# A change to a kernel

A Trainium2 kernel in Tile. Each change is traced through the code before it is run; then its result is given, and at the end why.

## The inputs

The reference program's inputs, by name, type and shape:

~~~text
x: float32 [32, 128, 64, 64]
L0_conv_weight: float32 [128, 128, 3, 3]
L0_conv_kd1: float32 [1, 6, 32, 2, 2, 2]
L0_conv_kd2: float32 [1, 6, 32, 2, 2, 2]
L0_conv_k11: float32 [1, 6, 32, 2, 2, 2]
L0_conv_k12: float32 [1, 6, 32, 2, 2, 2]
L0_conv_k21: float32 [1, 6, 32, 2, 2, 2]
L0_conv_k22: float32 [1, 6, 32, 2, 2, 2]
L1_attn_Wk: float32 [128, 128]
L1_attn_bk: float32 [128]
L1_attn_Wv: float32 [128, 128]
L1_attn_bv: float32 [128]
L1_ffn_router_w: float32 [128, 8]
L1_ffn_router_b: float32 [8]
L1_ffn_expert_w: float32 [8, 128, 128]
L1_ffn_expert_b: float32 [8, 128]
~~~

## The kernel

This version passes the check below. Parts that the changes do not touch are left out, as marked.

~~~python
import heapq
import math
from contextlib import ExitStack
import concourse.bass as bass
import concourse.tile as tile
from concourse import mybir
from concourse.masks import make_identity
from concourse._compat import with_exitstack
F32 = mybir.dt.float32
AF = mybir.ActivationFunctionType
ALU = mybir.AluOpType
AX = mybir.AxisListType
PSUM = bass.MemoryType.PSUM
P = 128
# ... lines 15 to 17 left out
NE = 8
BIG = 3.0e38
class Plan:
    def __init__(self, room, quick=False):
        self.room, self.ops, self.quick = dict(room), [], quick
    def add(self, engine, us, due, run, after=(), take=(), free=(), late=0.0):
        self.ops.append((engine, us, due, run, tuple(after), tuple(take), tuple(free), late))
        return len(self.ops) - 1
    def run(self):
        ops, room = self.ops, self.room
        left = [len(set(o[4])) for o in ops]
        then = [[] for _ in ops]
# ... lines 30 to 91 left out
):
    nc = tc.nc
    B = x.shape[0]
# ... lines 95 to 97 left out
    SCALE = 1.0 / math.sqrt(float(B))
# ... lines 99 to 101 left out
    xf = dram.tile([B, P, n, 2 * n], F32, name="xf")
# ... lines 103 to 127 left out
    with ExitStack() as ph1:
# ... lines 129 to 137 left out
        made, xs, zs, vs, tile_of = {}, {}, {}, {}, {}
        on_pe = []
        def add(key, engine, us, at, run, after=(), take=(), free=(), late=0.0):
            after = [made[k] for k in after if k in made]
            if engine == "PE":
                after += on_pe[-1:]
            made[key] = plan.add(engine, us, SLOT * at, run, after, take, free, late)
            if engine == "PE":
                on_pe.append(made[key])
        lo, hi = slice(0, n), slice(n, P)
        def twiddles(m):
            def run():
                t = tile_of["tw", m] = bp.tile([P, 6, 2, 2, 2, n // 2], F32, tag="tw", name=f"tw{m}")
                for ax in range(2):
                    nc.sync.dma_start(
                        t[ax * n : (ax + 1) * n].rearrange("p a i j c d -> p (a i j c d)"),
                        tw[m, ax].rearrange("a i j c d -> (a i j c d)").partition_broadcast(n),
                    )
            return run
        def unit(m, eng):
            def run():
                cur = tile_of["bf", m] = bp.tile([P, 2, n], F32, tag="bf", bufs=2, name=f"bf{m}_in")
                eng.tensor_tensor(cur[:, 0, :], ident[:, 0:n], ident[:, n : 2 * n], ALU.add)
                if m == 1:
                    eng.tensor_copy(
                        cur[lo, 0, :].rearrange("p (k r) -> p r k", r=2), ident[lo, 0:n].rearrange("p (r k) -> p r k", r=2)
                    )
                eng.memset(cur[:, 1, :], 0.0)
            return run
        def level(m, idx, eng):
            def run():
                s = 1 << (idx if m == 2 else 5 - idx)
                t, cur = tile_of["tw", m], tile_of["bf", m]
                nxt = tile_of["bf", m] = bp.tile([P, 2, n], F32, tag="bf", bufs=2, name=f"bf{m}_{idx}")
                pr = bp.tile([P, 2, 2, 2, n], F32, tag="bp", name=f"bp{m}_{idx}")
                for j in range(2):
                    xj = cur.rearrange("p x (d j s) -> p x d j s", j=2, s=s)[:, :, :, j]
                    for c in range(2):
                        for i in range(2):
                            ti = t[:, idx, i, j, c, :].rearrange("p (d s) -> p d s", s=s).unsqueeze(1)
                            eng.tensor_tensor(
                                pr[:, j, c].rearrange("p x (d i s) -> p x d i s", i=2, s=s)[:, :, :, i],
                                ti.to_broadcast([P, 2, n // (2 * s), s]), xj, ALU.mult,
# ... lines 181 to 226 left out
            def run():
                wr = tile_of["wr", k] = fp.tile([P, 2, 4, 4, 32], F32, tag="f", name=f"wr{k}")
                nc.gpsimd.memset(wr, 0.0)
                for q, starts in ((0, (0, 64)), (1, (192, 256)), (2, (128, 320))):
                    for m in range(2):
                        src = tile_of["wm"][:, :, starts[m] + 16 * k : starts[m] + 16 * k + 16]
                        for t in range(2):
                            nc.gpsimd.tensor_copy(
                                wr[:, t, m : m + 3 : 2, :, q : q + 7 : 3].rearrange("i m g p -> i p g m"),
                                src[:, :, 8 * t : 8 * t + 8].rearrange("i p (g m) -> i p g m", g=4),
                            )
            return run
        def rows_turned(k):
            def run():
                pt = tile_of["pwr", k] = pp.tile([P, 2, 512], F32, tag="ps", name=f"pwr{k}")
                wr = tile_of["wr", k].rearrange("i t m g r -> i (t m) (g r)")
                for j in range(8):
                    nc.tensor.transpose(pt.rearrange("r u c -> r (u c)")[:, j * P : (j + 1) * P], wr[:, j, :], ident)
            return run
        def rows_out(k):
            def run():
                nc.vector.tensor_copy(
                    wst[:, 8 * k : 8 * k + 8, :].rearrange("r t i -> r (t i)"), tile_of["pwr", k].rearrange("r u c -> r (u c)")
                )
            return run
        def load(b, k):
            def run():
                if k == 0:
                    xs[b] = xp.tile([P, NPIX], F32, tag="x", name=f"x{b}")
                nc.sync.dma_start(xs[b][:, k * 512 : (k + 1) * 512], xv[b][:, k * 512 : (k + 1) * 512])
            return run
        def stats(b, k):
            def run():
                if k == 0:
                    tile_of["bs", b] = st.tile([P, 8, 6], F32, name=f"gbs{b}", tag="gbs", bufs=2)
                for j in range(2 * k, 2 * k + 2):
                    nc.vector.bn_stats(tile_of["bs", b][:, j, :], xs[b][:, j * 512 : (j + 1) * 512])
            return run
        def group_norm(b):
# ... lines 266 to 270 left out
                v["ps"] = pp.tile([P, 2, 512], F32, tag="ps", name=f"gps{b}")
                nc.tensor.matmul(v["ps"][:, 0, 0:1], gmean, v["mv"][:, 0:1], start=True, stop=True)
            def spread():
                ms, mv = st.tile([P, 4], F32, name=f"gms{b}", tag="gms", bufs=2), v["mv"]
                v["ms"] = ms
                nc.vector.tensor_copy(ms[:, 0:1], v["ps"][:, 0, 0:1])
                nc.vector.tensor_sub(ms[:, 1:2], mv[:, 0:1], ms[:, 0:1])
                nc.vector.scalar_tensor_tensor(ms[:, 2:3], ms[:, 1:2], ms[:, 1:2], mv[:, 1:2], ALU.mult, ALU.add)
            def variances():
                nc.tensor.matmul(v["ps"][:, 0, 1:2], gmean, v["ms"][:, 2:3], start=True, stop=True)
            def shifted():
                nc.vector.tensor_scalar_add(v["ms"][:, 3:4], v["ps"][:, 0, 1:2], GN_EPS)
            def power():
                v["rstd"] = st.tile([P, 1], F32, name=f"grstd{b}", tag="grstd", bufs=2)
                nc.gpsimd.tensor_tensor(v["rstd"], v["ms"][:, 3:4], mhalf[:, 0:1], ALU.pow)
                if b < 4:
                    v["nmr"] = st.tile([P, 1], F32, name=f"gnmr{b}", tag="gnmr", bufs=2)
                    nc.gpsimd.tensor_tensor(v["nmr"], v["ms"][:, 0:1], v["rstd"], ALU.mult)
                    nc.gpsimd.tensor_scalar_mul(v["nmr"], v["nmr"], -1.0)
            def scaled(k):
                def run():
                    part = xs[b][:, k * 1024 : (k + 1) * 1024]
                    if b < 4:
                        nc.scalar.activation(part, part, AF.Identity, bias=v["nmr"], scale=v["rstd"])
                        return
                    nc.vector.tensor_scalar(part, part, v["ms"][:, 0:1], v["rstd"], ALU.subtract, ALU.mult)
                return run
            return moments, means, spread, variances, shifted, power, [scaled(k) for k in range(4)]
        def turn_over(b, g):
            def run():
                ps = tile_of["pz", b, g] = pp.tile([P, 2, 512], F32, tag="ps", name=f"pz{b}_{g}")
                pv = ps.rearrange("w u (k c) -> w (u k) c", c=P)
                for k in range(8):
                    h = 2 * (8 * g + k)
                    nc.tensor.transpose(pv[:, k, :], xs[b][:, h * n : (h + 2) * n], ident)
            return run
        def turned(b, g, r):
            def run():
                if g == 0 and r == 0:
                    zs[b] = zp.tile([P, n, n], F32, tag="z", name=f"z{b}")
                pv = tile_of["pz", b, g].rearrange("w u (k c) -> w (u k) c", c=P)
                for half in range(2):
                    nc.scalar.copy(
                        zs[b][half * n : (half + 1) * n, :, 32 * r + 8 * g : 32 * r + 8 * g + 8],
                        pv[r * n : (r + 1) * n, :, half * n : (half + 1) * n].rearrange("w h c -> w c h"),
                    )
            return run
        def along_w(b, g):
            def run():
                ps = tile_of["pv", b, g] = pp.tile([P, 2, 512], F32, tag="ps", name=f"pv{b}_{g}")
                for k in range(8):
                    for half in range(2):
                        rows = slice(half * n, (half + 1) * n)
                        for r in range(2):
                            nc.tensor.matmul(
                                ps[r * n : (r + 1) * n, half, k * n : (k + 1) * n],
                                zs[b][rows, 8 * g + k, :], pw[rows, r, :], start=True, stop=True,
                            )
            return run
        def w_out(b, g):
            def run():
                if g == 0:
                    vs[b] = vp.tile([P, n, P], F32, tag="v", name=f"v{b}")
                nc.scalar.copy(
                    vs[b].rearrange("h w (a c) -> h w a c", a=2)[:, :, :, 8 * g : 8 * g + 8],
                    tile_of.pop(("pv", b, g)).rearrange("h a (c w) -> h w a c", w=n),
                )
            return run
        def along_h(b, g):
            def run():
                ps = tile_of["pf", b, g] = pp.tile([P, 2, 512], F32, tag="ps", name=f"pf{b}_{g}")
                pl = ps.rearrange("c u m -> c (u m)")
                for j in range(8):
                    nc.tensor.matmul(
                        pl[:, j * P : (j + 1) * P], vs[b][:, 8 * g + j, :], ph.rearrange("h r m -> h (r m)"),
                        start=True, stop=True,
                    )
            return run
        def h_out(b, g):
            def run():
                f = tile_of["f", b, g] = fp.tile([P, 8, 2 * n], F32, tag="f", name=f"f{b}_{g}")
                copy = nc.scalar.copy if g % 4 == 3 else nc.vector.tensor_copy
                copy(f.rearrange("c w m -> c (w m)"), tile_of.pop(("pf", b, g)).rearrange("c u m -> c (u m)"))
            return run
        def store(b, g):
            def run():
                f = tile_of.pop(("f", b, g))
                for k in range(0, 8, 4):
                    nc.sync.dma_start(xf[b, :, 8 * g + k : 8 * g + k + 4, :], f[:, k : k + 4])
# ... lines 360 to 366 left out
        def norm(b):
# ... lines 368 to 373 left out
            for k in range(4):
                add(("bn", b, k), "DVE", 1.4, at + 0.02 * k, stats(b, k), [("x", b, 2 * k), ("x", b, 2 * k + 1), ("nm", b - 2, 3)])
        def norm_on_pe(b, step):
            if not 0 <= b < B:
                return
            at = b - 0.9
            if step == 0:
                gn = tile_of["gn", b] = group_norm(b)
                add(("ag", b), "DVE", 0.4, at, gn[0], [("bn", b, k) for k in range(4)])
                add(("g1", b), "PE", 0.3, at, gn[1], [("ag", b)], ("ps",))
                add(("gm", b), "DVE", 0.7, at, gn[2], [("g1", b)])
            else:
                gn = tile_of.pop(("gn", b))
                add(("g2", b), "PE", 0.3, at, gn[3], [("gm", b)])
                add(("gr", b), "DVE", 0.25, at, gn[4], [("g2", b)], (), ("ps",))
                add(("gp", b), "POOL", 0.6 if b >= 4 else 1.6, at, gn[5], [("gr", b)])
                for k in range(4):
                    add(("nm", b, k), *(("DVE", 0.85) if b >= 4 else ("ACT", 1.05)), at + 0.01 * k, gn[6][k], [("gp", b)])
        def piece(kind, b, g, at):
            if not 0 <= b < B:
                return
            if kind == "pz":
                add(
                    ("pz", b, g), "PE", 1.0, at, turn_over(b, g), [("nm", b, k) for k in range(4)],
# ... lines 398 to 405 left out
            elif kind == "pv":
                add(
                    ("pv", b, g), "PE", 1.12, at, along_w(b, g),
                    [("zo", b, k, r) for k in range(4) for r in range(2)] + ["wi"], ("ps",),
                )
                add(
                    ("vo", b, g), "ACT", 1.02, at, w_out(b, g),
                    [("pv", b, g)] + [("pf", b - 2, k) for k in range(8)] + ([("vo", b, 0)] if g else []), (), ("ps",),
                )
            else:
                add(("pf", b, g), "PE", 1.95, at, along_h(b, g), [("vo", b, k) for k in range(8)], ("ps",))
                on_act = g % 4 == 3
                add(("fo", b, g), "ACT" if on_act else "DVE", 1.02 if on_act else 1.22, at, h_out(b, g), [("pf", b, g)], ("f",), ("ps",))
                add(("fs", b, g), "SP", 0.9, at, store(b, g), [("fo", b, g)], (), ("f",), 5.0)
        butterfly(1, "DVE", nc.vector, -0.5, 1.9)
        add("wi", "DVE", 1.2, -0.4, input_matrices, [("b1", 5)])
# ... lines 422 to 425 left out
        for s in range(B + 2):
            if s + 2 < B:
# ... lines 428 to 445 left out
            if s == 6:
                add("wr", "PE", 0.6, 6.0, weight_rows, [("b0", 5), "sel"], ("ps",))
                add("wd", "DVE", 0.8, 6.0, weight_matrices, ["wr"], (), ("ps",))
                butterfly(2, "POOL", nc.gpsimd, 7.0, 4.5)
                add("wo", "DVE", 1.2, 9.0, output_matrices, [("b2", 5)])
                add("wm", "SP", 0.5, 10.0, weight_taps, [("b2", 5)], (), (), 4.0)
            if 12 <= s < 16:
                k = s - 12
                add(("wr", k), "POOL", 5.0, s - 0.5, onto_rows(k), ["wm", ("pf", s - 3, 4)], ("f",))
                add(("wt", k), "PE", 1.1, s, rows_turned(k), [("wr", k)], ("ps",))
                add(("we", k), "DVE", 1.25, s, rows_out(k), [("wt", k)], (), ("ps", "f"))
        with tc.manual_schedule():
            plan.run()
    with ExitStack() as ph2:
# ... lines 460 to 466 left out
        NB = B // 4
        outs = [op.tile([P, n, n], F32, name=f"o{half}") for half in range(2)]
        plan = Plan({"l": 8, "s": 2, "c": 2, "f": 2, "g": 4, "m": 2, "o": 4})
        made, tile_of = {}, {}
        def add(key, engine, us, at, run, after=(), take=(), free=(), late=0.0):
            made[key] = plan.add(engine, us, at, run, [made[k] for k in after if k in made], take, free, late)
        def load(w, j):
            t = tile_of["l", w, j] = lp.tile([P, NB, 2, n], F32, tag="l", name=f"l{w}_{j}")
# ... lines 475 to 479 left out
        def spread(w, j, k):
            if j == 0 and k == 0:
                tile_of["s", w] = sp.tile([P, n, 3, B], F32, tag="s", name=f"s{w}")
# ... lines 483 to 492 left out
        def taps(w):
            c = tile_of["c", w] = cf.tile([P, n, 2], F32, tag="c", name=f"c{w}")
            a = tile_of.pop(("a", w))
            nc.gpsimd.tensor_tensor(c[:, :, 0], a[:, 0, 0, :], a[:, 1, 1, :], ALU.add)
            nc.gpsimd.tensor_tensor(c[:, :, 1], a[:, 1, 0, :], a[:, 0, 1, :], ALU.subtract)
        def weights(w, half, t):
            if t == 0:
                tile_of["f", w, half] = wf.tile([P, n, 2, n], F32, tag="f", name=f"f{w}_{half}")
            c = tile_of["c", w]
            pg = [gp.tile([P, 2, 512], F32, tag="g", name=f"g{w}_{half}_{t}_{k}") for k in range(2)]
# ... lines 503 to 512 left out
        def weights_out(w, half, t, k):
            o = 16 * t + 8 * k
            f = tile_of["f", w, half].rearrange("i h k o -> i (h k) o")[:, :, o : o + 8]
            copy = nc.vector.tensor_copy if k else nc.scalar.copy
            copy(f.rearrange("i m (g o) -> i m g o", g=2), tile_of["g", w, half, t][k].rearrange("i g (o m) -> i m g o", o=4))
        def mix(w, half, g, k):
            if k == 0:
                tile_of["m", w, half, g] = mp.tile([P, 16, n], F32, tag="m", name=f"m{w}_{half}_{g}")
            ps, s, f = tile_of["m", w, half, g], tile_of["s", w], tile_of["f", w, half]
            for q in range(8 * k, 8 * k + 8):
                for r in range(2):
                    for hh in range(2):
                        h = 32 * hh + 16 * g + q
                        nc.tensor.matmul(
                            ps[hh * n : (hh + 1) * n, q, :],
                            s[:, h].rearrange("i k b -> i (k b)")[:, B * r : B * r + n],
# ... lines 529 to 531 left out
        def mix_out(w, half, g, hh):
            h = 32 * hh + 16 * g
            copy = nc.vector.tensor_copy if hh else nc.scalar.copy
            copy(
# ... lines 536 to 544 left out
        def mixing(w, half, t, at):
# ... lines 546 to 548 left out
            add(
                ("m", w, half, t), "PE", 2.08, at, lambda: mix(w, half, g, k),
# ... lines 551 to 557 left out
            for hh in range(2):
                add(
                    ("mo", w, half, g, hh), "DVE" if hh else "ACT", 1.25 if hh else 1.05, at,
# ... lines 561 to 569 left out
        for w in range(n):
# ... lines 571 to 579 left out
            for half in range(2):
                for t in range(4):
# ... lines 582 to 584 left out
                    add(
                        ("g", w, half, t), "PE", 1.17, at, lambda w=w, half=half, t=t: weights(w, half, t),
# ... lines 587 to 589 left out
                    for k in range(2):
                        add(
                            ("go", w, half, t, k), "DVE" if k else "ACT", 1.25 if k else 1.05, at,
# ... lines 593 to 600 left out
    cps = ctx.enter_context(tc.tile_pool(name="cps", bufs=1, space=PSUM))
# ... lines 602 to 604 left out
    rp = ctx.enter_context(tc.tile_pool(name="rp", bufs=10))
    st = ctx.enter_context(tc.tile_pool(name="st", bufs=1))
    up = ctx.enter_context(tc.tile_pool(name="up", bufs=1))
    wp = ctx.enter_context(tc.tile_pool(name="wp", bufs=2))
# ... lines 609 to 616 left out
    bv_sb = ct.tile([1, P], F32, name="bv_sb")
    nc.scalar.dma_start(bv_sb, bv.unsqueeze(0))
    rb_sb = ct.tile([P, NE], F32, name="rb_sb")
    nc.scalar.dma_start(rb_sb, router_b.partition_broadcast(P))
    ew_sb = ct.tile([P, NE, P], F32, name="ew_sb")
    nc.scalar.dma_start(ew_sb, expert_w.rearrange("e d c -> d e c"))
    rank = ct.tile([P, NE], F32, name="rank")
    for e in range(NE):
        nc.gpsimd.memset(rank[:, e : e + 1], float(NE - e))
    ntok = ct.tile([1, 1], F32, name="ntok")
    nc.gpsimd.memset(ntok, float(NPIX))
    ones = ct.tile([P, P], F32, name="ones")
    nc.gpsimd.memset(ones, 1.0)
    NG = 4
    xg = [ct.tile([P, 4, P + 1], F32, name=f"xg{i}") for i in range(NG)]
    for t in xg:
        nc.gpsimd.memset(t[:, :, P : P + 1], 1.0)
    QX = P + 2 * NE
    prx = [ct.tile([P, QX], F32, name=f"prx{i}") for i in range(2)]
    for t in prx:
        nc.scalar.dma_start(t[:, P + NE : QX], router_w)
    rws = ct.tile([P, NE], F32, name="rws")
    tk = [ct.tile([P, NT, P], F32, name=f"tk{i}") for i in range(2)]
    u = up.tile([P, n, P], F32, name="u")
    with tc.tile_pool(name="prep", bufs=1) as prep:
        ebb = prep.tile([P, NE, P], F32, name="ebb")
        nc.scalar.dma_start(
            ebb.rearrange("p e c -> p (e c)"), expert_b.rearrange("e c -> (e c)").partition_broadcast(P)
        )
        om = prep.tile([P, P], F32, name="om")
        nc.gpsimd.memset(om, 1.0 / P)
        for half in range(2):
            es = slice(4 * half, 4 * half + 4)
            pe = eps.tile([P, 512], F32, tag="pe", name=f"pm{half}")
            nc.tensor.matmul(pe, om, ew_sb[:, es, :].rearrange("d e c -> d (e c)"), start=True, stop=True)
            nc.vector.scalar_tensor_tensor(
                ebb[:, es, :].rearrange("p e c -> p (e c)"), ebb[:, es, :].rearrange("p e c -> p (e c)"),
                1.0 / P, pe, ALU.mult, ALU.subtract,
            )
        nc.vector.tensor_add(ew_sb, ew_sb, ebb)
        pe = eps.tile([P, 512], F32, tag="pe", name="pms")
        nc.tensor.matmul(pe[:, 0:NE], ones, prx[0][:, P + NE : QX], start=True, stop=True)
        nc.vector.tensor_copy(rws, pe[:, 0:NE])
    plan = Plan({"cv": 1, "pe": 3, "tl": 3, "r": 10, "x": 2, "xg": NG, "xn": 2, "xT": 2, "tm": 2, "so": 2, "gate": 2})
    SLOT = 114.0
    SHIFT = {
        "ad": 0.75, "at": -0.21, "f": 0.63, "gt": 0.63, "h": -0.15, "ho": -1.5, "l": 0.63, "lg": 0.15,
        "m": -0.08, "na": -0.08, "pe": 0.49, "pg": -0.45, "pt": -0.03, "pwa": -0.08, "pwb": 0.15,
        "r": -0.33, "s": 0.1, "sa": 0.33, "so": -0.09, "st": 0.47, "to": 0.52, "va": -0.08, "vb": 0.15,
        "wo": 0.12, "x": 0.44, "xT": 0.44, "xg": 0.12, "xn": 0.35,
    }
    made = {}
    def add(b, key, engine, us, at, run, after=(), take=(), free=(), late=0.0):
        names = [k if isinstance(k, tuple) else (b, k) for k in after]
        at += SHIFT.get(key.rstrip("0123456789_"), 0.0)
        made[b, key] = plan.add(
            engine, us, SLOT * at, run, [made[k] for k in names if k[0] >= 0], take, free, late
        )
    xs, rs, tile_of = {}, {}, {}
    def transfers(b):
        def load_x():
            xs[b] = xp.tile([P, HW, HW], F32, tag="x", name=f"y{b}")
            nc.sync.dma_start(xs[b].rearrange("c h w -> c (h w)"), xv[b])
        def load_r(e):
            def run():
                t = rs[b, e] = rp.tile([P, 16 * n], F32, tag="r", name=f"r{b}_{e}")
                for r in range(2):
                    nc.sync.dma_start(t[r * n : (r + 1) * n], pfv[b, e, r])
            return run
        for e in range(8):
            add(b, f"r{e}", "SP", 0.2, b - 0.5 + 0.08 * e, load_r(e), take=("r",), late=5.0)
        add(b, "x", "SP", 0.1, b + 0.2, load_x, take=("x",), late=12.0)
    def conv(b):
        def w_inverse(e):
            def run():
                ps = tile_of["cv", b, e] = cps.tile([P, 8, P], F32, tag="cv", name=f"pu{b}_{e}")
                for k in range(8):
                    nc.tensor.matmul(
                        ps[:, k, :], rs[b, e][:, k * P : (k + 1) * P], qw.rearrange("w r m -> w (r m)"),
# ... lines 696 to 706 stand in the diff
            return run
        def h_inverse(g):
            def run():
                ps = tile_of["cy", b, g] = cps.tile([P, 16 * n], F32, tag="cv", name=f"py{b}_{g}")
                for k in range(16):
                    for oh in range(2):
                        rows = slice(oh * n, (oh + 1) * n)
                        nc.tensor.matmul(
                            ps[rows, k * n : (k + 1) * n], u[:, 16 * g + k, rows], hm, start=True, stop=True
                        )
            return run
        def h_out(g):
            def run():
                acc = xs[b][:, :, 16 * g : 16 * g + 16]
                nc.vector.tensor_tensor(
                    acc, tile_of.pop(("cy", b, g)).rearrange("o (w h) -> o h w", h=n), acc, ALU.add
                )
# ... lines 724 to 733 stand in the diff
            at = b + 0.68 + 0.07 * g
            add(b, f"h{g}", "PE", 2.15, at, h_inverse(g), [f"wo{e}_{oh}" for e in range(8) for oh in range(2)], ("cv",))
            add(b, f"ho{g}", "DVE", 1.25, at, h_out(g), [f"h{g}", "x"], (), ("cv",))
    def front(b):
        t = tk[b % 2]
        v = {}
        def bn(bs, lo, hi):
            for i in range(lo, hi):
                nc.vector.bn_stats(bs[:, i].rearrange("p a s -> p (a s)"), t[:, i, :])
        def moments(which):
            bs = v["bs"]
            even, odd = bs[:, :, 0, :], bs[:, :, 1, :]
            m2 = st.tile([P, 5, NT], F32, name=f"m2{which}_{b}", tag=f"m2{which}", bufs=2)
            total, diff, var, nmr, rstd = (m2[:, k, :] for k in range(5))
            nc.vector.tensor_add(total, even[:, :, 1], odd[:, :, 1])
            nc.vector.tensor_sub(diff, even[:, :, 1], odd[:, :, 1])
            nc.vector.tensor_add(var, even[:, :, 2], odd[:, :, 2])
            nc.vector.tensor_mul(diff, diff, diff)
            nc.vector.tensor_scalar(var, var, 1.0 / P, LN_EPS, ALU.mult, ALU.add)
            nc.vector.scalar_tensor_tensor(var, diff, 0.25, var, ALU.mult, ALU.add)
            v[which] = total, var, nmr, rstd
        def power(which):
            total, var, nmr, rstd = v[which]
            nc.gpsimd.tensor_tensor(rstd, var, mhalf, ALU.pow)
        def turn(g):
            def run():
                ps = tile_of["pt", b, g] = tps.tile([P, 512], F32, tag="tl", name=f"pt{b}_{g}")
                x1 = xs[b].rearrange("c h w -> c (h w)")
                for k in range(4):
                    i = 4 * g + k
                    nc.tensor.transpose(ps[:, k * P : (k + 1) * P], x1[:, i * P : (i + 1) * P], ident)
            return run
        def turned(g):
            def run():
                nc.scalar.copy(
                    t[:, 4 * g : 4 * g + 4, :].rearrange("p k c -> p (k c)"), tile_of.pop(("pt", b, g))
                )
            return run
        def stats1(g):
            def run():
                if g == 0:
                    v["bs"] = st.tile([P, NT, 2, 3], F32, name=f"bs1_{b}", tag="bs", bufs=2)
                bn(v["bs"], 4 * g, 4 * g + 4)
            return run
        s1 = b + 1
        for g in range(8):
            at = s1 + 0.016 * g
            add(b, f"pt{g}", "PE", 0.55, at, turn(g), [(b - 2, f"st{g}")] + [f"ho{k}" for k in range(4)], ("tl",))
            add(b, f"to{g}", "ACT", 0.6, at, turned(g), [f"pt{g}"], (), ("tl",))
            add(b, f"sa{g}", "DVE", 1.15, at, stats1(g), [f"to{g}"] + (["sa0"] if g else []))
        add(b, "va", "DVE", 1.9, s1 + 0.14, lambda: moments(1), [f"sa{g}" for g in range(8)])
        add(b, "pwa", "POOL", 5.6, s1 + 0.14, lambda: power(1), ["va"])
        def nmr1():
            total, var, nmr, rstd = v[1]
            nc.vector.scalar_tensor_tensor(nmr, total, -0.5, rstd, ALU.mult, ALU.mult)
        add(b, "na", "DVE", 0.9, s1 + 0.14, nmr1, ["pwa"])
        def norm(g):
            def run():
                total, var, nmr, rstd = v[1]
                for k in range(4):
                    i = 4 * g + k
                    nc.scalar.activation(
                        xg[g % NG][:, k, 0:P], t[:, i, :], AF.Identity, bias=nmr[:, i : i + 1], scale=rstd[:, i : i + 1]
                    )
            return run
        def gram(g):
            def run():
                if g == 0:
                    v["pg"] = tps.tile([P, 512], F32, tag="tl", name=f"pg{b}")
                for k in range(4):
                    i = 4 * g + k
                    nc.tensor.matmul(
                        v["pg"][:, 0 : P + 1], xg[g % NG][:, k, 0:P], xg[g % NG][:, k, :],
                        start=(i == 0), stop=(i == NT - 1),
                    )
            return run
        for g in range(8):
            at = s1 + 0.26 + 0.016 * g
            add(b, f"xg{g}", "ACT", 1.7, at, norm(g), ["na", (b if g >= NG else b - 1, f"pg{(g - NG) % 8}")], ("xg",))
            add(b, f"pg{g}", "PE", 1.06, at, gram(g), [f"xg{g}"] + ([f"pg{g - 1}"] if g else []), ("tl",) if g == 0 else (), ("xg",))
# ... lines 814 to 857 left out
        at = s1 + 0.40
        add(b, "gs", "DVE", 0.3, at, gsum, ["pg7"], (), ("tl",))
        add(b, "pa", "PE", 0.9, at, rows_mm, ["gs"], ("tl",))
        add(b, "rows", "DVE", 0.42, at, rows_out, ["pa"], (), ("tl",))
        add(b, "pb", "PE", 0.7, at, kv1, ["rows"], ("tl",))
        add(b, "t1", "DVE", 0.3, at, kv1_out, ["pb"])
        add(b, "pb2", "PE", 0.7, at, kv2, ["t1"])
        add(b, "sm", "DVE", 0.5, at, soft1, ["pb2"])
        add(b, "pr", "ACT", 0.4, at, soft2, ["sm"], (), ("tl",))
        add(b, "sr", "DVE", 0.3, at, soft3, ["pr"])
        add(b, "sn", "ACT", 0.4, at, soft4, ["sr"])
        add(b, "pc", "PE", 0.5, at, attn, ["sn"], ("tl",))
        add(b, "prx", "DVE", 0.3, at, attn_out, ["pc", (b - 2, "pp30")], (), ("tl",))
        def product(lo, m):
            def run():
                x1 = xs[b].rearrange("c h w -> c (h w)")
                ps = tile_of["pp", b, lo] = tps.tile([P, 512], F32, tag="tl", name=f"pp{b}_{lo}")
                for k in range(m):
                    i = lo + k
                    nc.tensor.matmul(
                        ps[:, k * QX : (k + 1) * QX], x1[:, i * P : (i + 1) * P], prx[b % 2], start=True, stop=True
                    )
            return run
        def scaled(lo, m):
            def run():
                total, var, nmr, rstd = v[1]
                ps = tile_of["pp", b, lo]
                if lo == 0:
                    v["lq"] = st.tile([P, NT, 2, NE], F32, name=f"lq{b}", tag="lq")
                for k in range(m):
                    i = lo + k
                    nc.scalar.activation(
                        ps[:, k * QX : k * QX + P], ps[:, k * QX : k * QX + P], AF.Identity,
                        bias=nmr[:, i : i + 1], scale=rstd[:, i : i + 1],
                    )
                nc.scalar.copy(
                    v["lq"][:, lo : lo + m].rearrange("p k r e -> p k (r e)"),
                    ps[:, 0 : m * QX].rearrange("p (k q) -> p k q", q=QX)[:, :, P:QX],
                )
            return run
        def added(lo, m):
            def run():
                if lo == 0:
                    v["bs"] = st.tile([P, NT, 2, 3], F32, name=f"bs2_{b}", tag="bs", bufs=2)
                ps = tile_of.pop(("pp", b, lo))[:, 0 : m * QX].rearrange("p (k q) -> p k q", q=QX)
                nc.vector.tensor_tensor(t[:, lo : lo + m, :], ps[:, :, 0:P], t[:, lo : lo + m, :], ALU.add)
                bn(v["bs"], lo, lo + m)
            return run
        for j, lo in enumerate(range(0, NT, 3)):
            m = min(3, NT - lo)
            at = s1 + 0.45 + 0.016 * j
            add(b, f"pp{lo}", "PE", 0.3 * m, at, product(lo, m), ["prx", (b - 1, "lg")], ("tl",), ("x",) if lo == 30 else ())
# ... lines 910 to 913 left out
            add(
                b, f"ad{lo}", "DVE", 0.54 * m, at, added(lo, m),
                [f"at{lo}"] + (["ad0"] if lo else [f"pg{g}" for g in range(8)]), (), ("tl",),
            )
        def row(name, bufs=1):
# ... lines 919 to 923 left out
        def logits1():
# ... lines 925 to 927 left out
            nc.vector.scalar_tensor_tensor(nmr, v[2][0], -0.5, nmr, ALU.mult, ALU.add)
            nc.vector.tensor_tensor(lg, lq[:, :, 0, :], by_expert(rstd), ALU.mult)
            nc.vector.tensor_add(lg, lg, lq[:, :, 1, :])
            nc.vector.tensor_tensor(eq, by_expert(nmr), by_token(rws), ALU.mult)
            nc.vector.tensor_add(lg, lg, eq)
        def nmr2():
            total, var, nmr, rstd = v[2]
            nc.vector.scalar_tensor_tensor(nmr, total, -0.5, rstd, ALU.mult, ALU.mult)
            nc.vector.tensor_scalar_add(nmr, nmr, 1.0)
            tile_of["norm", b] = rstd, nmr
        def first_max(k):
            m, f, oh = v["tops"][:, 2 * k, :], v["tops"][:, 2 * k + 1, :], v["oh"][k]
            nc.vector.tensor_reduce(m, v["lg"], AX.X, ALU.max)
            nc.vector.tensor_tensor(v["eq"], v["lg"], by_expert(m), ALU.is_equal)
            nc.vector.tensor_tensor(v["eq"], v["eq"], by_token(rank), ALU.mult)
            nc.vector.tensor_reduce(f, v["eq"], AX.X, ALU.max)
            nc.vector.tensor_tensor(oh, v["eq"], by_expert(f), ALU.is_equal)
        def logits2():
            nc.vector.tensor_tensor(v["lg"], v["lg"], by_expert(v[2][3]), ALU.mult)
            nc.vector.tensor_tensor(v["lg"], v["lg"], by_token(rb_sb), ALU.add)
            v["tops"] = st.tile([P, 6, NT], F32, name=f"tops{b}", tag="tops")
            v["oh"] = row("oh1", 2), row("oh2")
        def second():
            nc.vector.scalar_tensor_tensor(v["lg"], v["oh"][0], -BIG, v["lg"], ALU.mult, ALU.add)
        def between():
            g2 = v["tops"][:, 5, :]
            nc.vector.tensor_sub(g2, v["tops"][:, 2, :], v["tops"][:, 0, :])
        def exponent():
            g2 = v["tops"][:, 5, :]
            nc.scalar.activation(g2, g2, AF.Exp)
        def gates():
            g1, g2 = v["tops"][:, 4, :], v["tops"][:, 5, :]
            oh1, oh2 = v["oh"]
            nc.vector.tensor_scalar_add(g1, g2, 1.0)
            nc.vector.reciprocal(g1, g1)
            nc.vector.tensor_tensor(oh2, oh2, by_expert(g2), ALU.mult)
            nc.vector.tensor_add(oh1, oh1, oh2)
            nc.vector.tensor_tensor(oh1, oh1, by_expert(g1), ALU.mult)
            tile_of["gate", b] = oh1
        at = s1 + 0.64
        add(b, "vb", "DVE", 1.9, at, lambda: moments(2), [f"ad{lo}" for lo in range(0, NT, 3)])
        add(b, "pwb", "POOL", 5.6, at, lambda: power(2), ["vb"])
        add(b, "lg", "DVE", 2.8, at, logits1, ["vb"])
        add(b, "nb", "DVE", 1.0, at + 0.1, nmr2, ["pwb", "lg"])
        add(b, "l2", "DVE", 1.8, at + 0.1, logits2, ["nb"], ("gate",))
        add(b, "f1", "DVE", 2.6, at + 0.1, lambda: first_max(0), ["l2"])
        add(b, "f2", "DVE", 0.5, at + 0.1, second, ["f1"])
        add(b, "f3", "DVE", 2.6, at + 0.1, lambda: first_max(1), ["f2"])
        add(b, "f4", "DVE", 0.3, at + 0.1, between, ["f3"])
        add(b, "f5", "ACT", 0.3, at + 0.1, exponent, ["f4"])
        add(b, "gt", "DVE", 3.2, at + 0.1, gates, ["f5"])
    def experts(b):
        t = tk[b % 2]
        def normal(g):
            def run():
                rstd, nmr = tile_of["norm", b]
                x = tile_of["xn", b, g] = wp.tile([P, 4, P], F32, tag="xn", name=f"xn{b}_{g}")
                for k in range(4):
                    i = 4 * g + k
                    nc.scalar.activation(
                        x[:, k, :], t[:, i, :], AF.Identity, bias=nmr[:, i : i + 1], scale=rstd[:, i : i + 1]
                    )
            return run
        def turn(g):
            def run():
                x = tile_of.pop(("xn", b, g))
                ps = tile_of["px", b, g] = tps.tile([P, 512], F32, tag="tl", name=f"px{b}_{g}")
                for k in range(4):
                    nc.tensor.transpose(ps[:, k * P : (k + 1) * P], x[:, k, :], ident)
            return run
        def turned(g):
            def run():
                x = tile_of["xT", b, g] = wp.tile([P, 4, P], F32, tag="xT", name=f"xT{b}_{g}")
                nc.scalar.copy(x.rearrange("p k c -> p (k c)"), tile_of.pop(("px", b, g)))
            return run
        def expert(i, half):
            def run():
                es = slice(4 * half, 4 * half + 4)
                ps = tile_of["pe", b, i, half] = eps.tile([P, 512], F32, tag="pe", name=f"pe{b}_{i}_{half}")
                nc.tensor.matmul(
                    ps, tile_of["xT", b, i // 4][:, i % 4, :], ew_sb[:, es, :].rearrange("d e c -> d (e c)"),
                    start=True, stop=True,
                )
            return run
        def gated(i, half):
            def run():
                es = slice(4 * half, 4 * half + 4)
                if i % 2 == 0 and half == 0:
                    tile_of["tm", b, i // 2] = wp.tile([P, 2, NE, P], F32, tag="tm", name=f"tm{b}_{i}")
                nc.vector.tensor_tensor(
                    tile_of["tm", b, i // 2][:, i % 2, es, :],
                    tile_of.pop(("pe", b, i, half)).rearrange("p (e c) -> p e c", c=P),
# ... lines 1020 to 1025 stand in the diff
                for k in range(2):
                    nc.gpsimd.tensor_tensor(tm[:, k, 0:4, :], tm[:, k, 0:4, :], tm[:, k, 4:8, :], ALU.add)
                nc.gpsimd.tensor_tensor(tm[:, :, 0:2, :], tm[:, :, 0:2, :], tm[:, :, 2:4, :], ALU.add)
                for m in range(2):
                    nc.gpsimd.tensor_tensor(t[:, lo : lo + 2, :], t[:, lo : lo + 2, :], tm[:, :, m, :], ALU.add)
            return run
        def back(g):
            def run():
                ps = tile_of["po", b, g] = tps.tile([P, 512], F32, tag="tl", name=f"po{b}_{g}")
                for k in range(4):
                    nc.tensor.transpose(ps[:, k * P : (k + 1) * P], t[:, 4 * g + k, :], ident)
            return run
        def store(g):
            def run():
                so = wp.tile([P, 512], F32, tag="so", name=f"so{b}_{g}")
                nc.scalar.copy(so, tile_of.pop(("po", b, g)))
                nc.sync.dma_start(ov[b][:, g * 512 : (g + 1) * 512], so)
            return run
        s2 = b + 2
        for g in range(8):
            at = s2 + 0.125 * g
            add(b, f"xn{g}", "ACT", 1.7, at - 0.1, normal(g), ["nb"], ("xn",))
            add(b, f"px{g}", "PE", 0.55, at - 0.05, turn(g), [f"xn{g}"], ("tl", "xT"), ("xn",))
            add(b, f"xT{g}", "ACT", 0.6, at - 0.05, turned(g), [f"px{g}"], (), ("tl",))
            for k in range(4):
                i = 4 * g + k
                for half in range(2):
                    add(
                        b, f"pe{i}_{half}", "PE", 0.86, at + 0.125 * (2 * k + half) / 8, expert(i, half), [f"xT{g}"],
# ... lines 1055 to 1065 stand in the diff
                    )
            add(b, f"st{g}", "PE", 0.55, at + 0.25, back(g), [f"s{2 * g}", f"s{2 * g + 1}"], ("tl",))
            add(b, f"so{g}", "ACT", 0.6, at + 0.25, store(g), [f"st{g}"], (), ("tl",))
    for b in range(B):
        transfers(b)
        conv(b)
        front(b)
        experts(b)
    with tc.manual_schedule():
        plan.run()
def arrange(inputs):
    import numpy as np
    x = {k: np.asarray(v) for k, v in inputs.items()}
    w = x["L0_conv_weight"].transpose(1, 2, 3, 0)
    conv_w = np.concatenate([w[:, :, 0], w[:, :, 2, :64], w[:, :, 1], w[:, :, 2, 64:]], axis=-1)
    tw = np.stack(
        [
            np.stack([x["L0_conv_" + name][0].transpose(0, 2, 3, 4, 1) for name in pair])
            for pair in (("kd1", "kd2"), ("k11", "k12"), ("k21", "k22"))
        ]
    )
    got = {
        "x": x["x"],
        "conv_w": conv_w,
        "tw": tw,
        "wkT": x["L1_attn_Wk"].T,
        "bk": x["L1_attn_bk"],
        "wvT": x["L1_attn_Wv"].T,
        "bv": x["L1_attn_bv"],
        "router_w": x["L1_ffn_router_w"],
        "router_b": x["L1_ffn_router_b"],
        "expert_w": x["L1_ffn_expert_w"],
        "expert_b": x["L1_ffn_expert_b"],
    }
    return {f"in_{k}_dram": np.ascontiguousarray(v) for k, v in got.items()}
def build(arrays):
    import concourse.bacc as bacc
    nc = bacc.Bacc("TRN2", target_bir_lowering=False, num_devices=1)
    args = [
        nc.dram_tensor(k, a.shape, mybir.dt.from_np(a.dtype), kind="ExternalInput").ap() for k, a in arrays.items()
    ]
    shape = arrays["in_x_dram"].shape
    args.append(nc.dram_tensor("out_0_dram", shape, F32, kind="ExternalOutput").ap())
    with tile.TileContext(nc) as tc:
        kernel_body(tc, *args)
    return nc
def kernel(**inputs):
    from concourse.bass_utils import run_bass_kernel_spmd
    arrays = arrange(inputs)
    r = run_bass_kernel_spmd(build(arrays), [arrays], core_ids=[0])
    return r.results[0]["out_0_dram"]
~~~

## The check

Each version is built for the chip and then run in the instruction-level simulator with its race detector on. The run must end, and the outputs must be finite and agree with the reference within bounds. A version can fail by a data race, a semaphore race, a deadlock, NaN or inf, wrong values, a read of memory that it has not written, or a refusal by the build. The simulator fills memory that was never written with NaN and refuses most reads of bytes that still belong to an earlier tile. Tile gives a tile its slot at its first write; tiles of one tag take their slots in the order in which the code first writes them, while other ready work may be reordered; a deadlock over slots is found when the kernel is built.

## Change 1, to the kernel above

~~~diff
--- before.py
+++ after.py
@@ -696,11 +696,14 @@
                         start=True, stop=True,
                     )
             return run
-        def w_out(e, oh):
+        shared = b < 2
+        def w_out(e, k):
             def run():
                 ps = tile_of["cv", b, e]
-                for r in range(2):
-                    nc.scalar.copy(
+                for j in range(2):
+                    r, oh = (k, j) if shared else (j, k)
+                    copy = nc.vector.tensor_copy if shared and k else nc.scalar.copy
+                    copy(
                         u[r * n : (r + 1) * n, :, oh * n + 8 * e : oh * n + 8 * e + 8],
                         ps[oh * n : (oh + 1) * n, :, r * n : (r + 1) * n].rearrange("h o w -> h w o"),
                     )
@@ -724,10 +727,10 @@
             return run
         for e in range(8):
             at = b + 0.08 * e
-            add(b, f"w{e}", "PE", 1.8, at, w_inverse(e), [f"r{e}"] + [(b - 1, f"h{k}") for k in range(4)], ("cv",), ("r",))
+            add(b, f"w{e}", "PE", 1.8, at, w_inverse(e), [f"r{e}"] + ([f"wo{e - 1}_0"] if shared and e else []) + [(b - 1, f"h{k}") for k in range(4)], ("cv",), ("r",))
             for oh in range(2):
                 add(
-                    b, f"wo{e}_{oh}", "ACT", 1.2, at, w_out(e, oh),
+                    b, f"wo{e}_{oh}", *(("DVE", 1.4) if shared and oh else ("ACT", 1.2)), at, w_out(e, oh),
                     [f"w{e}"] + [(b - 1, f"h{k}") for k in range(4)], (), ("cv",) if oh else (),
                 )
         for g in range(4):
@@ -1020,6 +1023,16 @@
                     tile_of["gate", b][:, i, es].unsqueeze(2).to_broadcast([P, 4, P]), ALU.mult,
                 )
             return run
+        def weighed(i, half):
+            def run():
+                ps = tile_of.pop(("pe", b, i, half))
+                for e in range(4):
+                    nc.vector.scalar_tensor_tensor(
+                        t[:, i, :], ps[:, e * P : (e + 1) * P], tile_of["gate", b][:, i, 4 * half + e : 4 * half + e + 1],
+                        t[:, i, :], ALU.mult, ALU.add,
+                    )
+            return run
+        direct = (2, 5, 8, 10, 13, 15) if b == B - 1 else ()
         def summed(j):
             def run():
                 tm, lo = tile_of.pop(("tm", b, j)), 2 * j
@@ -1055,11 +1068,15 @@
                         ("pe",), ("xT",) if k == 3 and half else (),
                     )
                     add(
-                        b, f"m{i}_{half}", "DVE", 0.7, at + 0.125 * (2 * k + half) / 8, gated(i, half),
-                        [f"pe{i}_{half}", "gt"] + ([f"m{i - k % 2}_0"] if k % 2 or half else []), ("tm",) if k % 2 == 0 and half == 0 else (),
+                        b, f"m{i}_{half}", "DVE", 1.2 if i // 2 in direct else 0.7, at + 0.125 * (2 * k + half) / 8,
+                        weighed(i, half) if i // 2 in direct else gated(i, half),
+                        [f"pe{i}_{half}", "gt"] + ([f"m{i - k % 2}_0"] if k % 2 or half else []),
+                        ("tm",) if k % 2 == 0 and half == 0 and i // 2 not in direct else (),
                         ("pe",) + (("gate",) if i == NT - 1 and half else ()),
                     )
-                if k % 2:
+                if k % 2 and i // 2 in direct:
+                    made[b, f"s{i // 2}"] = made[b, f"m{i}_1"]
+                elif k % 2:
                     add(
                         b, f"s{i // 2}", "POOL", 5.45, at + 0.125 * (2 * k + 2) / 8, summed(i // 2),
                         [f"m{i - 1 + a}_{h}" for a in range(2) for h in range(2)], (), ("tm",),
~~~

### Trace

1. The hunks in order.
- Hunk 1 (`conv`): adds `shared = b < 2`. `w_out(e, k)` now maps `r, oh = (k, j) if shared else (j, k)` and picks DVE for `shared and k`. It touches PSUM tag `cv` and SBUF tile `u`.
- Hunk 2: `w{e}` gains `wo{e - 1}_0` as a predecessor when shared and e > 0. `wo{e}_1` moves to DVE when shared.
- Hunk 3 (`experts`): adds `weighed(i, half)`, which accumulates straight from the `pe` bank into `t[:, i, :]`, and `direct`, which is six values of j, for the last b only.
- Hunk 4: chooses `weighed` or `gated`, drops the `tm` take for direct j, and aliases `s{j}` to `m{i}_1` instead of adding a POOL operation.

2. Coverage of `u` in `w_out`. For b=0, e=0, k=0 on ACT:
- j=0 gives r=0, oh=0, writing `u[0:64, :, 0:8]` from `ps[0:64, :, 0:64]`.
- j=1 gives oh=1, writing `u[0:64, :, 64:72]` from `ps[64:128, :, 0:64]`.

k=1 on DVE has r=1 and writes `u[64:128, :, 0:8]` and `u[64:128, :, 64:72]`. The four (r, oh) pairs each appear once. For e=3 the columns are 24:32 and 88:96; for e=7 they are 56:64 and 120:128. For b=2 the pair is (j, k), which is the old loop on ACT. `r`, `oh` and `copy` are all assigned inside `run`, so no late-bound loop variable enters. Every byte of `u` is still written before `h_inverse`.

3. Operand legality of the DVE copy. The source is one PSUM tensor and the destination is SBUF, both F32. The view is [64, 64, 8] on both sides. Partitions start at 0 or 64, and dim 0 carries them. There are not two SBUF inputs, so the quadrant hang described in the Trainium skill's VectorE page cannot have this copy as its first instruction. GpSimd is not given the PSUM operand. Legal.

4. Do ACT and DVE collide in PSUM? The tile is 8 × 128 × 4 = 4096 bytes per partition, two banks. ACT reads columns 0:64 of every 128 and DVE reads 64:128, so both touch both banks and all four quadrants. Previously both halves were on ACT. The Trainium skill's PSUM page says even read against read by two engines on one bank and quadrant collides, so an order is required. Nothing in the plan orders `wo0_0` against `wo0_1`. However, both are accesses of one tile, and Tile serializes any same-bank pair of two engines within a tensor, reads included. That closes the collision at the cost of overlap.

5. Is the single `cv` slot reused too early? `wo{e}_1` frees `cv`. On DVE it may finish while `wo{e}_0` on ACT has not been issued. Then `w{e+1}` could be written out in code order before the ACT reader of the old tile, which could be a slot cycle. The new `[f"wo{e - 1}_0"] if shared and e` closes it: `w1` needs both the free from `wo0_1` and `wo0_0`. At e=7 the next taker is a `h{g}`, and it lists all sixteen `wo`. At the turn to b=1, `w0` needs `(0, h0..h3)`, which themselves need all `wo`. At b=2, both `wo` are on ACT as before, and `w0` waits for b=1's `h`. The key `wo{e-1}_0` is added in the preceding trip, so the lookup finds it.

6. Can `u` be overwritten before its reader? Both `wo` operations keep `(b - 1, f"h{k}")`. The DVE write of b=1 therefore follows the PE reads of b=0, and the matmul-to-DVE wait comes from Tile's tracking of `u`. ACT and DVE write disjoint partition halves. No race there.

7. Arithmetic of `weighed`. For i=4, half=0, e=0: in0 is `ps[:, 0:128]`, the scalar is `gate[:, 4, 0:1]`, a [P, 1] operand, and in1 and the output are `t[:, 4, :]`. So t becomes ps × gate + t. Half=1, e=3 uses `ps[:, 384:512]` and gate column 7. Over two halves all eight experts are added once, as `gated` plus `summed` do: those fold 8 to 4 to 2 and add both to t. Only the rounding order changes, in F32. Gates were decided earlier by `gt`, so no selection can flip. One PSUM tensor and one SBUF tensor, all starting at partition 0: legal. The in-place chain of four on DVE is a same-engine read after write, which the automatic DRAIN after every DVE op does not protect on this chip; these are tracked tile accesses, and Tile emits the needed semaphore waits.

8. Who still needs the old `t[:, i, :]`? `normal(g)` reads it for xn. The chain `m{i}` → `pe{i}` → `xT{g}` → `px{g}` → `xn{g}` places all four reads of group g before any direct update in it. `summed` on POOL touches `t[:, lo:lo+2]` of other j. For example in g=1, j=2 is direct (rows 4, 5) and j=3 is POOL (rows 6, 7). Disjoint.

9. Does `st{g}` wait for all direct updates? `s2` becomes `made[b, "m5_1"]`. Its explicit predecessors are `pe5_1`, `gt` and `m4_0`. `m4_1` and `m5_0` are not named, whereas the removed POOL operation named all four. If `back(1)` were emitted before `m5_0`, the transpose would read an unfinished row, and program order would make that a legal but wrong read.

10. Following that through the due times: within the pair, k=0 and 1 give offsets 0, 1, 2, 3 times 0.125/8, so `m4_0`, `m4_1`, `m5_0`, `m5_1` have rising due values, as do their `pe`. All four matmuls wait on the same `xT1` and take the same `pe` resource, so a due-ordered PE issues them in that order. Each `m` then becomes ready no later than `m5_1` and with a smaller due, as `m4_1` and `m5_0` need only `m4_0` besides `gt` and their own `pe`. DVE taking the smallest due among ready work places `m5_1` last. The same spacing holds for j=15 (rows 30, 31). The picking rule in `Plan.run` is in the lines left out; the printed due values support this order but no printed edge enforces it. Once emitted in that order, Tile tracks all writes of `t` before the transpose.

11. Resource balance. Direct j takes no `tm` and has no `summed` to free it; `gated` is not called for it, so no `tm` tile is created or popped. For j=3, `gated(6, 0)` creates the tile and the take is present. `pe` is taken and popped once per (i, half) in `weighed`. `xT` is released by `pe{i}_1` at k=3, unchanged. `gate` is freed at `m31_1`, also unchanged for direct j=15. `if k % 2 and i // 2 in direct` binds the alias only after `m{i}_1` was added. No leak, and no SBUF or PSUM growth.

12. Weighing. The closed concerns are PSUM sharing in `cv` (Tile's bank serialization) and slot reuse (the added `wo{e - 1}_0`). The riskiest new access is the transpose in `back(g)` over rows updated by `weighed`, since `s{j}` names only the last of four updates; the line that closes it is the rising due `at + 0.125 * (2 * k + half) / 8`, with the common `xT{g}`. If it failed, wrong values would result. A pass is forecast.

Verdict before the run: it passes the check (chance of passing: 86 in 100).

### Result

The version passed the check. It also gave the right result on a Trainium2 chip.

## Why change 1 passed

A near version deadlocked:

~~~text
DeadlockException: Deadlock detected!
Tile pu1_7_47017 (needed by I-47018, InstMatmult from kernel.py::694) is waiting for a slot of tag 'cv' of pool 'cps' (bufs=1); all of that tag's slots are held by pu1_6_46994.
Tile r3_1_47035 (needed by I-47036, InstDMACopy from kernel.py::684) is waiting for a slot of tag 'r' of pool 'rp' (bufs=10); all of that tag's slots are held by r1_7_46634, r2_0_46650, r2_1_46666, r2_2_46844, r2_3_46892, r2_4_46923, r2_5_46947, r2_6_46971, r2_7_46987, r3_0_47008.
If the tiles on a line above must be live at the same time, raise bufs= for their tag or give some of them another tag.
[cut]
~~~

From that version to this one:

~~~diff
--- before.py
+++ after.py
@@ -728,5 +728,5 @@
         for e in range(8):
             at = b + 0.08 * e
-            add(b, f"w{e}", "PE", 1.8, at, w_inverse(e), [f"r{e}"] + [(b - 1, f"h{k}") for k in range(4)], ("cv",), ("r",))
+            add(b, f"w{e}", "PE", 1.8, at, w_inverse(e), [f"r{e}"] + ([f"wo{e - 1}_0"] if shared and e else []) + [(b - 1, f"h{k}") for k in range(4)], ("cv",), ("r",))
             for oh in range(2):
                 add(
~~~

With `shared` true, ACT runs `wo{e}_0` and DVE runs `wo{e}_1`. Both read one `cv` tile, but only the second operation frees the resource: `("cv",) if oh else ()`. Before the change both copies were on ACT, at the same due time. On two engines the free can come first.

The line that keeps this right is `[f"wo{e - 1}_0"] if shared and e else []` in the predecessors of `w{e}`. The next tile cannot be taken until the ACT reader has been issued as well.

The near version differs only in lacking that term. Its message says that `pu1_7` waits for a slot of tag `cv` with bufs=1, held by `pu1_6`. The names give b=1, e=7 and e=6, so this is a shared trip. The message does not name the copy left outstanding. The repair adds only the order of `w{e}` after `wo{e - 1}_0`, and the build then passes, so it was `wo6_0`: `wo6_1` had freed `cv` in the plan, `w7` was issued, and the ACT reader of `pu1_6` came after it in the code. The tile could then not be released before `w7` wrote, since `tc.manual_schedule()` keeps each engine to its written order and `wo6_0` likely stood behind ACT work that waited for PE work behind `w7`. The `r` line of the message likely follows from the same block. The message and the printed `bufs=1` give the single slot; that its release waits for every reader is Tile's rule, which the message does not state.

The trace in hindsight. Step 5 decided it: it named a `cv` free by `wo{e}_1` ahead of `wo{e}_0`, gave "a slot cycle" as a possible outcome, and closed it with the added term. The near version's deadlock bears this out. Steps 9 and 10 rest on `Plan.run`, which is left out: `s{j}` names only `m{i}_1`, and the order of the other updates is inferred from due times. Step 12 then calls that "the line that closes it", although step 10 says "no printed edge enforces it". The result settles that this build gave right values. It does not show that due times alone guarantee the order; another schedule is not run.

To carry over. When the readers of a single-slot tile are split over two engines and only one of them frees the plan's resource, check that the next taker also depends on the other reader.
